# A change to a kernel

A Trainium2 kernel in raw Bass. Each change is traced through the code before it is run; then its result is given, and at the end why.

## The inputs

From the reference program:

~~~python
kernel_name = 'mk_lm_tower_d1_tok_ids1024_r4_7cb979'
~~~

The reference program's inputs, by name, type and shape:

~~~text
x: int32 [32, 128]
L0_tok_level_emb: float32 [32, 256]
L0_attn_w_in: float32 [512, 256]
L0_attn_b_in: float32 [512]
L0_attn_w_dt: float32 [256, 256]
L0_attn_b_dt: float32 [256]
L0_attn_A_log: float32 [256, 16]
L0_attn_w_B: float32 [16, 256]
L0_attn_b_B: float32 [16]
L0_attn_w_C: float32 [16, 256]
L0_attn_b_C: float32 [16]
L0_attn_D: float32 [256]
L0_attn_w_out: float32 [256, 256]
L0_attn_b_out: float32 [256]
L0_attn_gamma: float32 [256]
L0_attn_beta: float32 [256]
L0_ffn_router_w: float32 [8, 256]
L0_ffn_w1: float32 [8, 256, 1024]
L0_ffn_w2: float32 [8, 1024, 256]
~~~

## The kernel

This version passes the check below. Parts that the changes do not touch are left out, as marked.

~~~python
import concourse.bass as bass
from concourse import mybir
from contextlib import ExitStack
BATCH, SEQ = 32, 128
NTOK = BATCH * SEQ
LEVELS = 32
HID = 256
STATE = 16
FFN = 1024
EXPERTS = 8
TOPK = 2
CAP = max(1, int(1.25 * NTOK / EXPERTS * TOPK))
TOK_SCALE = 0.15
EPS = 1e-5
P = 128
GCH = P // STATE
GROUPS = HID // GCH
CHUNK = 512
NCHUNK = NTOK // CHUNK
TILES = CHUNK // P
COPIES = 4 * LEVELS
COMBOS = 3 * LEVELS
PAIRS = CHUNK // 2
PG = GROUPS // 2
NPAIR = NTOK // 2
TAB_UP = 8.0
ARG_UP = 256.0
ARG_MAX = 240.0
TT = 256
REGION = TOPK * CAP
DUMMY_ROW = EXPERTS * REGION
FR = 3
FTILES = (TOPK * NTOK + EXPERTS * (TT - 1)) // TT
NROWS = DUMMY_ROW + TT
XW = HID + EXPERTS + 1
INIT_PARTS = 9
DROP = 1.0e6
X_UP = 16.0
W_UP = 64.0
H_UP = 16.0
def channel_order():
    order = []
    for half in range(2):
        for row in range(P):
            strip, block, e = row // 32, (row % 32) // GCH, row % GCH
            order.append(half * P + (4 * block + strip) * GCH + e)
    return order
def program(nc, x_tok, level_emb, w_inT, b_in, w_dtT, b_dt, a_log, w_BT, b_B, w_CT, b_C, d_skip,
            w_outT, b_out, gamma, beta, router_wT, w1, w2, out):
    f32, bf16, f16, i32 = mybir.dt.float32, mybir.dt.bfloat16, mybir.dt.float16, mybir.dt.int32
    ALU, ACT, AX = mybir.AluOpType, mybir.ActivationFunctionType, mybir.AxisListType
    ctx = ExitStack()
    with ctx:
        def sb(name, shape, dt=f32):
            return ctx.enter_context(nc.sbuf_tensor(name, shape, dt))
        def ps(name, shape, dt=f32):
            return ctx.enter_context(nc.psum_tensor(name, shape, dt))
        def sem(name):
            return ctx.enter_context(nc.semaphore(name))
        level_dram = nc.dram_tensor("level_scratch", [2, BATCH, SEQ // 2], f16, kind="Internal").ap()
        code_dram = nc.dram_tensor("code_scratch", [BATCH, SEQ // 2], f16, kind="Internal").ap()
        rows_dram = nc.dram_tensor("dispatch_rows", [NROWS, XW], f32, kind="Internal").ap()
        WSEC = 2 * FFN
        weights = sb("weights", [P, EXPERTS * 4 * WSEC], f16)
        W1H, W1L, W2H, W2L = range(4)
        def wsec(e, which, at, n):
            return weights[:, bass.ds((e * 4 + which) * WSEC + at, n)]
        scratch = weights[:, 4 * 4 * WSEC:].bitcast(f32)
        T_N = HID * STATE
# ... lines 70 to 72 left out
        QUARTERS = 4
        QN, QG = T_N // QUARTERS, PG // QUARTERS
# ... lines 75 to 87 left out
        def part(phase, n, dt=f32):
            words = n if dt in (f32, i32) else n // 2
            at = used[phase]
            used[phase] += words
            assert used[phase] <= arena_n
            a = arena[:, at:at + words]
            return a if dt == f32 else a.bitcast(dt)
        SC, SDX, SCB, SZ, SRB, SHB = [0] + [P + k * HID for k in range(5)]
        NSMALL = P + 5 * HID
        SMALL_AT = (0, SDX, SZ, NSMALL)
# ... lines 98 to 107 left out
        ARING, CRING = 4, 4
# ... lines 109 to 116 left out
        PIECE = FFN // 2
        PIECES = 8
# ... lines 119 to 126 left out
        SEGS = 2 * CHUNK // SEQ
        def segs(t):
            return t.rearrange("p (s k) -> p s k", s=SEGS)
        def slot_of(n, at_first, later):
            return n % at_first if n < PG else n % later
        def last_user(n, at_first, later):
            mine = slot_of(n, at_first, later)
            return next((m for m in range(n - 1, -1, -1) if slot_of(m, at_first, later) == mine), None)
        def ring_slot(n):
            return ring[slot_of(n, RING0, RING)]
        def even_part(n):
            return ring_slot(n)[:, 0:CHUNK]
        def odd_part(n):
            return ring_slot(n)[:, CHUNK:]
        def both_parts(n, j):
            return ring_slot(n).rearrange("p (two q k) -> p two q k", two=2, q=2)[:, :, j, :]
        def aslot(n):
            return a_slots[slot_of(n, ARING0, ARING)]
        def caslot(n):
            return ca_slots[slot_of(n, CRING0, CRING)]
        rows4 = sb("rows4", [P, TILES, HID])
        x2T = [x.rearrange("p (j c t) -> p j c t", j=2, c=2) for x in (spare[:, 1536:2048], spare[:, 2048:2560])]
        payload = [sb("payload", [P, TILES, XW]), spare[:, 0:TILES * XW].rearrange("p (j w) -> p j w", j=TILES)]
        x_hi = [pay[:, :, 0:HID].bitcast(f16)[:, :, 0:HID] for pay in payload]
# ... lines 151 to 161 left out
        wo = sb("wo", [P, 2, HID])
        rw = sb("rw", [P, 2, EXPERTS])
        segmask = sb("segmask", [P, TILES * EXPERTS])
        row_base = sb("row_base", [P, EXPERTS])
# ... lines 166 to 171 left out
        def tmp(parts, *dims):
            n = 1
            for d in dims:
                n *= d
            at = pro_at[0]
            pro_at[0] += n
            assert pro_at[0] <= 2 * WSEC
            return pro[0:parts, at:at + n]
# ... lines 180 to 188 left out
        NP = HID + 2 * STATE
# ... lines 190 to 209 left out
        NE = EXPERTS
# ... lines 211 to 228 left out
        REGION_TILES = REGION // TT
        FIRST_LATE = 3
        LATE_PER_STEP = 4
        STARTS = [0] * FIRST_LATE + [PIECES // LATE_PER_STEP * k + 6 for k in range(EXPERTS - FIRST_LATE)]
        PEELED = 5
        LEAST_TILES = FR * PEELED + 3
        MAX_TILES = FTILES + STARTS[-1]
        FT = -(-MAX_TILES // FR) * FR + FR
# ... lines 237 to 241 left out
        def row(n):
            at = row_at[0]
            row_at[0] += n
            assert row_at[0] <= 2 * CHUNK
            return v_sb[0:1, at:at + n]
# ... lines 247 to 249 left out
        cnt, n8, nt, ntc, begin, steps_ = row(2 * NE), row(NE), row(NE), row(NE), row(NE), row(NE)
        ex, bel, rw1, rw2 = row(FT), row(FT), row(FT), row(FT)
        real, ex2 = row(FT), row(FT)
        tile_expert = sb("tile_expert", [1, FT], i32)
        tile_row = sb("tile_row", [1, FT], i32)
        tile_count = sb("tile_count", [1, 1], i32)
        tgate = [part(1, 2) for k in range(FR)]
        gate = [part(1, 2) for k in range(FR)]
        tok_i = [part(1, 2, i32) for k in range(FR)]
        bank = [ps(f"bank{k}", [P, CHUNK]) for k in range(4)]
        zbank = bank[0]
        misc = ps("misc", [P, CHUNK])
        abank, cbank, bbank = bank[0], bank[1:3], [bank[3], misc]
        ybank = ps("ybank", [P, CHUNK])
        pre = ps("pre", [P, TILES * HID])
        xTp16 = misc[:, :].bitcast(f16).rearrange("p (l c t) -> p l c t", l=2, c=2)
        def item_bank(kind, n, k):
            return bbank[b_at[kind, n, k] % 2]
        def logit_bank(cp):
            return item_bank("L", cp, 0)[:, 0:TILES * NE].rearrange("p (j e) -> p j e", e=NE)
        def count_bank(cp):
            return item_bank("N", cp, 0)[:, 0:2 * P].rearrange("p (k f) -> p k f", k=2)[:, :, 0:TILES * 2 * NE]
        yb = [ybank, pre[:, 0:CHUNK], pre[:, CHUNK:2 * CHUNK]]
        ld_tok, ld_emb, ld_w, ld_p, ld_a, ld_d, ld_g = [sem(f"ld_{k}") for k in ("tok", "emb", "w", "p", "a", "d", "g")]
        consts = sem("consts")
        consts2 = sem("consts2")
        rows_init = sem("rows_init")
        vstep = sem("vstep")
        lev_out, lev_back = sem("lev_out"), sem("lev_back")
        p_var, p_std, p_x0, p_x0T, p_x0Ts, p_xs, p_x, p_z, p_xsT, p_xsTs, p_dbc, p_abs, p_exp = [
            sem(f"p_{k}") for k in ("var", "std", "x0", "x0T", "x0Ts", "xs", "x", "z", "xsT", "xsTs", "dbc", "abs", "exp")]
        p_zc, p_ez, p_eA, p_dtx, p_shift, p_before, p_hot, onehot_ready = [
            sem(f"p_{k}") for k in ("zc", "ez", "eA", "dtx", "shift", "before", "hot", "onehot")]
        ident_ready = sem("ident_ready")
        q_arg, q_decay, q_val, q_hi, q_own, q_before, q_bval, q_bhi, s_val, s_hi = [
            sem(f"q_{k}") for k in ("arg", "decay", "val", "hi", "own", "before", "bval", "bhi", "sval", "shi")]
        slots_clear = sem("slots_clear")
        ac_ready, b_table_ready, s_ready, small_pool = sem("ac_ready"), sem("b_table"), sem("s_ready"), sem("small_pool")
        a_ready, a_copied, ca_ready, ca_copied = sem("a_ready"), sem("a_copied"), sem("ca_ready"), sem("ca_copied")
        b_ready, scan_done, sum_done, v_done = sem("b_ready"), sem("scan_done"), sem("sum_done"), sem("v_done")
        even_v, even_p, odd_p = sem("even_v"), sem("even_p"), sem("odd_p")
        pre_ready, hb_ready, var1, std1, t1_ready, h_ready = [
            sem(k) for k in ("pre_ready", "hb_ready", "var1", "std1", "t1_ready", "h_ready")]
        var2, std2, nrm2, x2_ready, hi_ready, logit_taken = [
            sem(k) for k in ("var2", "std2", "nrm2", "x2_ready", "hi_ready", "logit_taken")]
        hot_ready, cnt_taken, route_done, h_stored = [
            sem(k) for k in ("hot_ready", "cnt_taken", "route_done", "h_stored")]
        scattered = [sem(f"scattered{k}") for k in range(2)]
        w_loaded = [sem(f"w_loaded{k}") for k in range(4)]
        w_hi, w_lo = sem("w_hi"), sem("w_lo")
        tiles_ready, scan_phase_over = sem("tiles_ready"), sem("scan_phase_over")
        f_in = [sem(f"f_in{k}") for k in range(FR)]
        f_tp, f_xT, f_h, f_g, f_hi, f_lo, f_y, f_tg, f_gate, f_meta, f_ys, f_out = [
            sem(f"f_{k}") for k in ("tp", "xT", "h", "g", "hi", "lo", "y", "tg", "gate", "meta", "ys", "out")]
        STEPS = (NCHUNK + 3) * PG
        NG = NCHUNK * PG
        T_SUM = 4
        L_STEP, N_STEP = 41, 45
        AFTER_A = (("C", 0, 0), ("Z", 9, 0), ("Z", 15, 1), ("T", 39, 0), ("T", 40, 1))
        AFTER_B = (("L", L_STEP, 0), ("N", N_STEP, 0))
        def after_decay(n):
            return [(kind, (n - at) // PG, k) for kind, at, k in AFTER_A
                    if (n - at) % PG == 0 and 0 <= (n - at) // PG < NCHUNK]
        def after_input(n):
            return [(kind, (n - at) // PG, k) for kind, at, k in AFTER_B
                    if (n - at) % PG == 0 and 0 <= (n - at) // PG < NCHUNK]
        A_ORDER = [item for n in range(STEPS) for item in ([("A", n, 0)] if n < NG else []) + after_decay(n)]
        B_ORDER = [("B", 0, 0)] + [item for n in range(STEPS)
                                   for item in ([("B", n + 1, 0)] if n + 1 < NG else []) + after_input(n)]
        a_at = {item: k for k, item in enumerate(A_ORDER)}
        b_at = {item: k for k, item in enumerate(B_ORDER)}
        VEC_EVEN = [4, 9, 14]
        POOL_EVEN = [g for g in range(PG) if g not in VEC_EVEN]
        def evens(group_list, n):
            c, g = divmod(n, PG)
            return len(group_list) * c + sum(1 for k in group_list if k < g)
        S_GATE, S_STATS1, S_GAMMA, S_H = (23, 7), (12, 14, 16, 18), 19, 26
        S_STATS2, S_NORM2, S_LOW = 28, 35, 46
        S_CHOOSE, S_PLACE = 2 * (L_STEP - PG) + 3, 2 * (N_STEP - PG) + 3
        A_STD1, A_STD2, A_NORM2, A_HIGH = 23, 34, 39, 42
        T_PROJECT, T_BASE = (9, 11, 13, 15), 23
        EARLY_CHUNKS = 6
        PER_CHUNK = FIRST_LATE * PIECES // EARLY_CHUNKS
        def piece_slot(k):
            return 4 + 7 * k
        def early_pieces(c):
            return [PER_CHUNK * (c - 1) + k for k in range(PER_CHUNK)] if 1 <= c <= EARLY_CHUNKS else []
        def late_pieces(i):
            t = FIRST_LATE * PIECES + LATE_PER_STEP * i
            return list(range(t, min(t + LATE_PER_STEP, EXPERTS * PIECES)))
        def pieces_before(i):
            return PIECES * sum(1 for s_ in STARTS if s_ <= i)
        def piece_stage(t):
            if t < FIRST_LATE * PIECES:
                return stage[:, (t % 2) * PIECE:(t % 2 + 1) * PIECE]
            return late_stage[t % 4]
        def wait(eng, s, n):
            if not isinstance(n, int) or n > 0:
                eng.wait_ge(s, n)
        def chunks(body):
            for c in range(NCHUNK + 3):
                body(c, c < NCHUNK, 1 <= c <= NCHUNK, 2 <= c <= NCHUNK + 1)
        def tile_steps(eng, *parts):
            count = eng.value_load(tile_count[0:1, 0:1], min_val=LEAST_TILES, max_val=MAX_TILES)
            for i in range(FR * PEELED):
                for part_, _ in parts:
                    part_(i // FR, i % FR)
            with eng.Fori(PEELED, -(-MAX_TILES // FR)) as m:
                for u in range(FR):
                    for part_, tiles_ahead in parts:
                        with eng.If(count > FR * m + u + tiles_ahead):
                            part_(m, u)
                        eng.end_ifs()
        def ahead(m, u, k):
            return FR * (m + (u + k) // FR) + (u + k) % FR, (u + k) % FR, m + (u + k) // FR
        block = ctx.enter_context(nc.Block())
        @block.sync
        def _(sp_):
# ... lines 368 to 389 left out
            dma(wo[:, :, :], w_outT.rearrange("(c p) n -> p c n", p=P)).then_inc(ld_g, 16)
            dma(rw[:, :, :], router_wT.rearrange("(c p) n -> p c n", p=P)).then_inc(ld_g, 16)
            sp_.wait_ge(lev_out, 32)
            dma(lev_all.rearrange("p two k -> p (two k)"),
# ... lines 394 to 402 left out
            def load_piece(t):
                early = t < FIRST_LATE * PIECES
                wait(sp_, w_lo, t - 1 if early else t - 3)
                e, k = divmod(t, PIECES)
                dst = piece_stage(t)
                if k < 4:
                    src = w1[bass.ds(e, 1), (k // 2) * P:(k // 2 + 1) * P, (k % 2) * PIECE:(k % 2 + 1) * PIECE]
                    dma(dst, src.rearrange("e p n -> p (e n)")).then_inc(w_loaded[t % 4], 16)
                else:
                    src = w2[bass.ds(e, 1), (k - 4) * 2 * P:(k - 3) * 2 * P, :].rearrange("e (j p) n -> p (e j) n", p=P)
                    dma(dst.rearrange("p (j n) -> p j n", j=2), src).then_inc(w_loaded[t % 4], 16)
            def store_h(cp):
                sp_.wait_ge(h_ready, TILES * cp + TILES)
                rows = out[bass.ds(cp * CHUNK, CHUNK), :].rearrange("(j p) n -> p j n", p=P)
                dma(rows, rows4[:, :, :]).then_inc(h_stored, 16)
            def body(c, main, prev, prev2):
                for q in range(GROUPS):
                    if main:
                        for k, t in enumerate(early_pieces(c)):
                            if q == max(piece_slot(k - 1), 0):
                                load_piece(t)
                    if prev and q == S_H + 1:
                        store_h(c - 1)
            chunks(body)
            for k in range(2):
                sp_.wait_ge(scattered[k], 16 * TILES * NCHUNK)
            sp_.wait_ge(tiles_ready, 1)
            sp_.wait_ge(scan_phase_over, 3)
            def load_x(i, s, first):
                if not first:
                    sp_.wait_ge(f_tp, i - FR + 1)
                    sp_.wait_ge(f_meta, i - FR + 1)
                row = sp_.value_load(tile_row[0:1, bass.ds(i, 1)], min_val=0, max_val=DUMMY_ROW)
                dma(x_in[s], rows_dram[bass.ds(row, TT), :].rearrange("(s p) w -> p s w", p=P)).then_inc(f_in[s], 16)
# ... lines 437 to 440 left out
            def step(m, u):
                load_x(FR * (m + 1) + u, u, False)
                if isinstance(m, int):
                    for t in late_pieces(FR * m + u + 1):
                        load_piece(t)
            tile_steps(sp_, (step, 2))
        @block.gpsimd
        def _(pool):
            g = nc.gpsimd
            n = [0]
            def link(ins):
                ins.then_inc(consts, 1)
                n[0] += 1
                pool.wait_ge(consts, n[0])
            def diag(t, last=False):
                link(g.memset(t[:, :], 0.0))
                link(g.affine_select(out=t[:, :], in_=t[:, :], compare_op=ALU.not_equal, fill=1.0, base=0,
                                     pattern=[[-1, P]], channel_multiplier=1))
# ... lines 459 to 510 left out
            DQ = QN // STATE
            def input_own(k):
                pool.wait_ge(p_dtx, 1)
                wait(pool, q_bval, k)
                g.tensor_tensor(b_own.rearrange(grid, n=STATE),
                                tmps[3][0:COMBOS, k * DQ:(k + 1) * DQ].unsqueeze(2).to_broadcast([COMBOS, DQ, STATE]),
                                dbc[0:COMBOS, HID:HID + STATE].unsqueeze(1).to_broadcast([COMBOS, DQ, STATE]),
                                ALU.mult).then_inc(q_own, 1)
# ... lines 519 to 525 left out
            def mul_even(c, g_):
                n_ = PG * c + g_
                pool.wait_ge(scan_done, n_ + 1)
                pool.wait_ge(ca_copied, n_ + 1)
                g.tensor_tensor(segs(even_part(n_))[:, :, 1:], segs(odd_part(n_))[:, :, 0:SEQ // 2 - 1],
                                segs(caslot(n_))[:, :, 1:], ALU.mult).then_inc(even_p, 1)
            def clear_later_slots():
                pool.wait_ge(ac_ready, QUARTERS)
                pool.wait_ge(b_table_ready, QUARTERS)
                pool.wait_ge(onehot_ready, 8)
                for k in range(RING0, RING):
                    g.memset(segs(ring[k][:, 0:CHUNK])[:, :, 0:1], 0.0)
                for k in range(ARING0, ARING):
                    g.memset(segs(a_slots[k])[:, :, 0:1], 0.0)
                pool.drain().then_inc(slots_clear, 1)
            def mul_odd(c, g_):
                n_ = PG * c + g_
                pool.wait_ge(scan_done, n_ + 1)
                if g_ == 0:
                    pool.wait_ge(a_copied, a_at["C", c, 0] + 1)
                if g_ in VEC_EVEN:
                    pool.wait_ge(even_v, evens(VEC_EVEN, n_) + 1)
                else:
                    pool.wait_ge(even_p, evens(POOL_EVEN, n_) + 1)
                pair = odd_part(n_).rearrange("p (q k) -> p q k", q=2)
                g.tensor_tensor(pair, pair, c_sb[c % 2].unsqueeze(1).to_broadcast([P, 2, PAIRS]), ALU.mult).then_inc(odd_p, 1)
            def send(cp, j, k):
                if j == 0 and k == 0:
                    pool.wait_ge(route_done, cp + 1)
                    pool.wait_ge(rows_init, 16 * (2 * INIT_PARTS + 1))
                g.indirect_dma_start(
                    out=rows_dram, out_offset=bass.IndirectOffsetOnAxis(slot_i[cp % 2][:, j, k:k + 1], 0),
                    in_=payload[cp % 2][:, j, :], in_offset=None, bounds_check=last_row,
                    oob_is_err=False).then_inc(scattered[cp % 2], 16)
            def body(c, main, prev, prev2):
                pairs = [(j, k) for j in range(TILES) for k in range(TOPK)]
                for g_ in range(PG):
                    if main:
                        if c == 0 and g_ == PG - 1:
                            clear_later_slots()
                        if g_ in POOL_EVEN:
                            mul_even(c, g_)
                        mul_odd(c, g_)
                        if c == 0 and g_ in (3, 7):
                            input_own(g_ // QG + 2)
                    if c >= 3 and g_ % 2 == 1:
                        send(c - 3, *pairs.pop(0))
            chunks(body)
            def step(m, u):
# ... lines 575 to 579 left out
                pool.reg_add(sums_sent, sums_sent, 32)
                pool.wait_ge(h_stored, 16 * NCHUNK)
                for k in range(2):
                    g.indirect_dma_start(
# ... lines 584 to 588 left out
            for k in range(2):
                pool.wait_ge(scattered[k], 16 * TILES * NCHUNK)
            pool.wait_ge(f_out, sums_sent)
        @block.scalar
        def _(act):
            A = nc.scalar.activation
# ... lines 595 to 602 left out
            LOW = slice(2 * LEVELS, COPIES)
            def decay_quarter(k):
                act.wait_ge(q_arg, k + 1)
                wait(act, q_val, k - 1)
                wait(act, q_bval, k - 1)
                A(decay[k % 2], ac_val[k % 2], ACT.Exp, scale=-1.0 / ARG_UP).then_inc(q_decay, 1)
            def high_quarter(k):
                act.wait_ge(q_val, k + 1)
                wait(act, ac_ready, k)
                A(ac_hi, ac_val[k % 2], ACT.Copy).then_inc(q_hi, 1)
            def high_input(k):
                act.wait_ge(q_bval, k + 1)
                A(bh_table[:, k * QN:(k + 1) * QN], b_val[k % 2], ACT.Copy).then_inc(q_bhi, 1)
            def high_small(k):
                act.wait_ge(s_val, k + 1)
                if k:
                    act.wait_ge(small_pool, 4)
                cols = slice(SMALL_AT[k], SMALL_AT[k + 1])
                A(small_h[LOW, cols], small[LOW, cols], ACT.Copy).then_inc(s_hi, 1)
# ... lines 622 to 638 left out
            def decay_a(c, g):
                n_ = PG * c + g
                act.wait_ge(a_ready, a_at["A", n_, 0] + 1)
                if n_ == PG:
                    act.wait_ge(slots_clear, 1)
                before = last_user(n_, ARING0, ARING)
                if before is not None:
                    act.wait_ge(scan_done, before + 1)
                A(segs(aslot(n_))[:, :, 1:], segs(abank[:, :])[:, :, 1:], ACT.Exp, scale=-1.0 / ARG_UP).then_inc(a_copied, 1)
            def copy_ca(c, g):
                n_ = PG * c + g
                act.wait_ge(ca_ready, n_ + 1)
                before = last_user(n_, CRING0, CRING)
                if before is not None:
                    if before % PG in VEC_EVEN:
                        act.wait_ge(even_v, evens(VEC_EVEN, before) + 1)
                    else:
                        act.wait_ge(even_p, evens(POOL_EVEN, before) + 1)
                A(caslot(n_), cbank[n_ % 2][:, :], ACT.Copy).then_inc(ca_copied, 1)
            def copy_c(c):
                wait(act, odd_p, PG * (c - 1))
                act.wait_ge(a_ready, a_at["C", c, 0] + 1)
                A(c_sb[c % 2], abank[:, 0:PAIRS], ACT.Copy).then_inc(a_copied, 1)
            def copy_z(c, half):
                act.wait_ge(a_ready, a_at["Z", c, half] + 1)
                wait(act, v_done, 2 * c + half)
                A(z_sb, abank[:, :], ACT.Copy, scale=1.0 / (TAB_UP * TAB_UP)).then_inc(a_copied, 1)
            def copy_turned(cp, k):
                act.wait_ge(a_ready, a_at["T", cp, k] + 1)
                if cp:
                    act.wait_ge(b_ready, b_at["L", cp - 1, 0] + 1)
                A(x2T[k], abank[:, :].rearrange("p (j c t) -> p j c t", j=2, c=2), ACT.Copy).then_inc(a_copied, 1)
            def weight_hi(t):
                act.wait_ge(w_loaded[t % 4], 16 * (t // 4 + 1))
                e, k = divmod(t, PIECES)
                which, at = (W1H, k * PIECE) if k < 4 else (W2H, (k - 4) * PIECE)
                A(wsec(e, which, at, PIECE), piece_stage(t), ACT.Copy, scale=W_UP).then_inc(w_hi, 1)
# ... lines 676 to 717 left out
            chunks(body)
            act.wait_ge(sum_done, 8 * NCHUNK)
            act.drain().then_inc(scan_phase_over, 1)
            A(nrm[:, 1, :], nrm[:, 0, :], ACT.Gelu)
            act.wait_ge(scan_phase_over, 3)
            def take_x(i, s, m):
                act.wait_ge(f_in[s], 16 * (m + 1))
                e = act.value_load(tile_expert[0:1, bass.ds(i, 1)], min_val=0, max_val=NE - 1)
                wait(act, f_gate, i - FR + 1)
                A(tgate[s][:, :].unsqueeze(2), x_in[s][:, :, bass.ds(HID + e, 1)], ACT.Tanh, scale=0.5).then_inc(f_tg, 1)
                act.wait_ge(f_tp, i + 1)
                wait(act, f_h, 4 * (i - FR + 1))
                A(x_T[s], xTp16, ACT.Copy).then_inc(f_xT, 1)
            def activate(i, s):
                for b in range(4):
                    act.wait_ge(f_h, 4 * i + b + 1)
                    wait(act, f_lo, 4 * (i - 1) + b + 1)
                    A(g_sb[b], bank[b][:, :], ACT.Gelu, scale=1.0 / (X_UP * W_UP)).then_inc(f_g, 1)
                    act.wait_ge(f_g, 4 * i + b + 1)
                    if b == 0:
                        wait(act, f_y, i - FR + 1)
                    A(h_hi[s][:, 2 * b:2 * b + 2, :], g_sb[b].rearrange("p (j t) -> p j t", j=2), ACT.Copy,
                      scale=H_UP).then_inc(f_hi, 1)
# ... lines 741 to 744 left out
            def step(m, u):
                i1, s1, _ = ahead(m, u, 1)
                i2, s2, m2 = ahead(m, u, 2)
                activate(i1, s1)
                take_x(i2, s2, m2)
                if isinstance(m, int):
                    for t in late_pieces(FR * m + u):
                        weight_hi(t)
            tile_steps(act, (step, 1))
        @block.vector
        def _(dve):
            v = nc.vector
            n = [0]
            def done(ins):
                ins.then_inc(vstep, 1)
                n[0] += 1
            def after():
                dve.wait_ge(vstep, n[0])
            def link(ins):
                done(ins)
                after()
# ... lines 766 to 826 left out
            DQ = QN // STATE
            LOW = slice(2 * LEVELS, COPIES)
            def decay_argument(k):
                wait(dve, q_hi, k - 1)
                link(v.tensor_tensor(ac_val[k % 2].rearrange(grid, n=STATE),
                                     expA[:, k * QN:(k + 1) * QN].rearrange(grid, n=STATE),
                                     dt_up[:, k * DQ:(k + 1) * DQ].unsqueeze(2).to_broadcast([COPIES, DQ, STATE]), ALU.mult))
                v.tensor_scalar(ac_val[k % 2], ac_val[k % 2], ARG_UP * ARG_MAX, None, ALU.min).then_inc(q_arg, 1)
            def decay_out(k):
                dve.wait_ge(q_decay, k + 1)
                v.tensor_tensor(ac_val[k % 2][LOW, :].rearrange(grid, n=STATE), decay[k % 2][LOW, :].rearrange(grid, n=STATE),
                                c_up[LOW, :].unsqueeze(1).to_broadcast([2 * LEVELS, DQ, STATE]), ALU.mult).then_inc(q_val, 1)
            def ac_to_table(k):
                dve.wait_ge(q_hi, k + 1)
                v.scalar_tensor_tensor(ac_table[:, k * QN:(k + 1) * QN], ac_hi, low_copy[:, :], ac_val[k % 2], ALU.mult,
                                       ALU.add).then_inc(ac_ready, 1)
            def input_before(k):
                wait(dve, q_bhi, k - 1)
                done(v.tensor_tensor(b_val[k % 2].rearrange(grid, n=STATE),
                                     before_q[:, k * DQ:(k + 1) * DQ].unsqueeze(2).to_broadcast([COMBOS, DQ, STATE]),
                                     before_q[:, HID:HID + STATE].unsqueeze(1).to_broadcast([COMBOS, DQ, STATE]), ALU.mult))
            def input_decayed(k):
                dve.wait_ge(q_decay, k + 1)
                after()
                done(v.tensor_tensor(b_val[k % 2], b_val[k % 2], decay[k % 2][0:COMBOS, :], ALU.mult))
            def input_pair(k):
                dve.wait_ge(q_own, k + 1)
                after()
                v.tensor_tensor(b_val[k % 2], b_val[k % 2], b_own, ALU.add).then_inc(q_bval, 1)
            def input_to_table(k):
                dve.wait_ge(q_bhi, k + 1)
                cols = slice(k * QN, (k + 1) * QN)
                v.tensor_tensor(bl_table[:, cols], b_val[k % 2], bh_table[:, cols], ALU.subtract).then_inc(b_table_ready, 1)
            def small_to_table(k):
                dve.wait_ge(s_hi, k + 1)
                cols = slice(SMALL_AT[k], SMALL_AT[k + 1])
                v.scalar_tensor_tensor(small_table[:, cols], small_h[LOW, cols], low_copy[LOW, :], small[LOW, cols], ALU.mult,
                                       ALU.add).then_inc(s_ready, 1)
            def set_marks(part_):
                ks = slice(0, PAIRS) if part_ == 0 else slice(PAIRS, NPAIR)
                UP = slice(0, 2 * LEVELS)
                done(v.tensor_scalar(two_marks[:, ks], lev_all[UP, 1, ks], lvl_id[UP, :], None, ALU.is_equal))
                for two in range(2):
                    v.tensor_scalar(split_marks[:, two, ks], lev_all[LOW, two, ks], lvl_id[LOW, :], None,
                                    ALU.is_equal).then_inc(onehot_ready, 1)
                v.tensor_scalar(pair_marks[:, ks], code_all[:, ks], pair_id[:, :], None, ALU.is_equal).then_inc(onehot_ready, 1)
                after()
                v.scalar_tensor_tensor(two_marks[:, ks], lev_all[UP, 0, ks], lvl_id[UP, :], two_marks[:, ks], ALU.is_equal,
                                       ALU.add).then_inc(onehot_ready, 1)
            def table_op(q):
                k, at = q // 8 + 1, q % 8
                if k < QUARTERS:
# ... lines 879 to 888 left out
                    if at == 5:
                        input_to_table(k)
                    if at == 6 and k + 1 < QUARTERS:
                        decay_argument(k + 1)
                if q == 3:
# ... lines 894 to 936 left out
            def scan(c, g):
                n_ = PG * c + g
                dve.wait_ge(a_copied, a_at["A", n_, 0] + 1)
                dve.wait_ge(b_ready, b_at["B", n_, 0] + 1)
                before = last_user(n_, RING0, RING)
                if before is not None:
                    dve.wait_ge(sum_done, before // 2 + 1)
                v.tensor_tensor_scan(odd_part(n_), aslot(n_), item_bank("B", n_, 0)[:, :], 0.0, ALU.mult, ALU.add).then_inc(scan_done, 1)
            def mul_even(c, g):
                n_ = PG * c + g
                dve.wait_ge(scan_done, n_ + 1)
                dve.wait_ge(ca_copied, n_ + 1)
                v.tensor_tensor(segs(even_part(n_))[:, :, 1:], segs(caslot(n_))[:, :, 1:],
                                segs(odd_part(n_))[:, :, 0:SEQ // 2 - 1], ALU.mult).then_inc(even_v, 1)
            def gate_z(c, half):
                dve.wait_ge(sum_done, 8 * c + 4 * half + 4)
                dve.wait_ge(a_copied, a_at["Z", c, half] + 1)
                wait(dve, pre_ready, 4 * c)
                halves = "p (two k) -> p two k"
                v.tensor_tensor(v_sb[:, half * CHUNK:(half + 1) * CHUNK].rearrange("p (k two) -> p two k", two=2),
                                ybank[:, :].rearrange(halves, two=2), z_sb.rearrange(halves, two=2), ALU.mult).then_inc(v_done, 1)
            def weight_lo(t):
                dve.wait_ge(w_hi, t + 1)
                e, k = divmod(t, PIECES)
                hi, lo, at = (W1H, W1L, k * PIECE) if k < 4 else (W2H, W2L, (k - 4) * PIECE)
                v.scalar_tensor_tensor(wsec(e, lo, at, PIECE), piece_stage(t), W_UP, wsec(e, hi, at, PIECE), ALU.mult,
                                       ALU.subtract).then_inc(w_lo, 1)
            def stats(src, j):
                done(v.bn_stats(bn6[:, j, :], src))
            def aggregate():
                after()
                done(v.tensor_copy(carried[:, :], bn6[:, 0, 0:1]))
                for j in range(TILES):
                    done(v.bn_aggr(mv[:, j, :], bn6[:, j, :]))
            def variance(ready):
                after()
                v.tensor_scalar(nrm[:, 0, :], mv[:, :, 1], EPS, None, ALU.add).then_inc(ready, 1)
            def end_op(cp, q):
# ... lines 975 to 980 left out
                if q in (S_GAMMA, S_GAMMA + 1):
                    if q == S_GAMMA:
                        if cp:
                            dve.wait_ge(a_ready, a_at["T", cp - 1, 1] + 1)
                        after()
                    for j in range(2 * (q - S_GAMMA), 2 * (q - S_GAMMA) + 2):
# ... lines 987 to 1019 left out
            def first_max(src, k, i):
                m = top[:, k, :]
                if i == 0:
                    done(v.tensor_reduce(m, src, AX.X, ALU.max))
                elif i == 1:
                    done(v.tensor_tensor(eq[:, :, :], src, m.unsqueeze(2).to_broadcast([P, TILES, NE]), ALU.is_ge))
                elif i == 2:
                    done(v.tensor_tensor_scan(cs[:, :], segmask[:, :], eq[:, :, :].rearrange("p j e -> p (j e)"), 0.0,
                                              ALU.mult, ALU.add))
                else:
                    return v.scalar_tensor_tensor(hot[:, :, k, :], cs[:, :].rearrange("p (j e) -> p j e", e=NE), 1.0,
                                                  eq[:, :, :], ALU.is_equal, ALU.mult)
            def choose(cp, i):
                if i == 0:
                    dve.wait_ge(b_ready, b_at["L", cp, 0] + 1)
                    v.tensor_copy(lg[:, :, :], logit_bank(cp)).then_inc(logit_taken, 1)
                    return
                if i == 1:
# ... lines 1038 to 1059 left out
            CHOOSE_STEPS, PLACE_STEPS = 13, 12
            def place(cp, i):
                flat = "p j k e -> p j (k e)"
                if i == 0:
                    dve.wait_ge(b_ready, b_at["N", cp, 0] + 1)
                    v.tensor_copy(counts[:, :, :], count_bank(cp)).then_inc(cnt_taken, 1)
                    return
# ... lines 1067 to 1096 left out
            def routing(cp, q, odd):
                i = 2 * (q - S_CHOOSE) + odd
                if 0 <= i < CHOOSE_STEPS:
                    choose(cp, i)
                i = 2 * (q - S_PLACE) + odd
                if 0 <= i < PLACE_STEPS:
                    place(cp, i)
            def body(c, main, prev, prev2):
                for q in range(GROUPS):
                    if main and q % 2 == 0:
                        scan(c, q // 2)
                    if prev:
# ... lines 1109 to 1113 left out
                    if main:
                        if q % 2 == 1 and q // 2 in VEC_EVEN:
                            mul_even(c, q // 2)
                        if q == S_GATE[0]:
# ... lines 1118 to 1161 left out
            def low_half(i, s):
                for b in range(4):
                    dve.wait_ge(f_hi, 4 * i + b + 1)
                    if b == 0:
                        wait(dve, f_y, i - FR + 1)
                    pair = "p (j t) -> p j t"
                    v.scalar_tensor_tensor(h_lo[s][:, 2 * b:2 * b + 2, :], g_sb[b].rearrange(pair, j=2), H_UP,
                                           h_hi[s][:, 2 * b:2 * b + 2, :], ALU.mult, ALU.subtract).then_inc(f_lo, 1)
            def meta(i, s, m):
                back = 0.5 / (H_UP * W_UP)
                dve.wait_ge(f_tg, i + 1)
                wait(dve, f_ys, i - FR + 1)
                v.tensor_scalar(gate[s][:, :], tgate[s][:, :], back, back, ALU.mult, ALU.add).then_inc(f_gate, 1)
                dve.wait_ge(f_in[s], 16 * (m + 1))
                wait(dve, f_out, 32 * (i - FR + 1))
                v.tensor_copy(tok_i[s][:, :].unsqueeze(2), x_in[s][:, :, XW - 1:XW].bitcast(i32)).then_inc(f_meta, 1)
            def evacuate(i, s):
                dve.wait_ge(f_y, i + 1)
                dve.wait_ge(f_gate, i + 1)
                wait(dve, f_out, 32 * (i - FR + 1))
                last = None
                for k in range(2):
                    last = v.tensor_scalar(y_sb[s][:, k, :], yb[s][:, k * HID:(k + 1) * HID], gate[s][:, k:k + 1], None,
                                           ALU.mult)
                last.then_inc(f_ys, 1)
# ... lines 1187 to 1189 left out
            def next_tiles(m, u):
                i1, s1, _ = ahead(m, u, 1)
                i2, s2, m2 = ahead(m, u, 2)
                low_half(i1, s1)
                meta(i2, s2, m2)
            def this_tile(m, u):
                i, s, _ = ahead(m, u, 0)
                evacuate(i, s)
                if isinstance(m, int):
                    for t in late_pieces(FR * m + u):
                        weight_lo(t)
            tile_steps(dve, (next_tiles, 1), (this_tile, 0))
        @block.tensor
        def _(pe):
            mm = nc.tensor.matmul
            pe.wait_ge(ident_ready, 1)
            pe.wait_ge(p_x0, 1)
# ... lines 1207 to 1212 left out
            for k in range(2):
                last = mm(ybank[0:COPIES, 0:HID], rowsT[:, k, :], pro_w[:, k, 0:HID], start=(k == 0), stop=(k == 1))
            last.then_inc(p_xs, 1)
            for k in range(2):
                last = mm(zbank[0:COPIES, 0:HID], rowsT[:, k, :], pro_w[:, k, HID:], start=(k == 0), stop=(k == 1))
            last.then_inc(p_z, 1)
            pe.wait_ge(p_x, 1)
# ... lines 1220 to 1225 left out
            for k in range(2):
                last = mm(ybank[0:COPIES, 0:NP], rowsT[:, k, :], pro_p[:, k, :], start=(k == 0), stop=(k == 1))
            last.then_inc(p_dbc, 1)
            pe.wait_ge(consts2, 1)
            pe.wait_ge(p_dtx, 1)
            mm(bank[1][0:COMBOS, 0:HID], shift, tmps[3][0:LEVELS, :], start=True, stop=True)
            mm(bank[1][0:COMBOS, HID:HID + STATE], shift, dbc[0:LEVELS, HID:HID + STATE], start=True, stop=True).then_inc(p_shift, 1)
            UP, LOW = slice(0, 2 * LEVELS), slice(2 * LEVELS, COPIES)
            def pairs_of(c):
                return slice(c * PAIRS, (c + 1) * PAIRS)
            def tile_cols(c, j):
                return token_marks[:, c * CHUNK + j * P:c * CHUNK + (j + 1) * P]
            def small_cols(at, n):
                return small_table[:, at:at + n]
            def expand_ac(c, g):
                n_ = PG * c + g
                wait(pe, a_copied, a_at["A", n_, 0])
                wait(pe, ca_copied, n_ - 1)
                if g == 0 and c < 2:
                    pe.wait_ge(onehot_ready, 4 * (c + 1))
                if c == 0 and g % QG == 0:
                    pe.wait_ge(ac_ready, g // QG + 1)
                for j in range(2):
                    cols = slice((2 * g + j) * P, (2 * g + j + 1) * P)
                    half = slice(j * PAIRS, (j + 1) * PAIRS)
                    a_last = mm(abank[:, half], ac_table[UP, cols], two_marks[:, pairs_of(c)], start=True, stop=True)
                    c_last = mm(cbank[n_ % 2][:, half], ac_table[LOW, cols], split_marks[:, 0, pairs_of(c)], start=True, stop=True)
                    if j == 1:
                        a_last.then_inc(a_ready, 1)
                        c_last.then_inc(ca_ready, 1)
            def expand_c(c):
                if c == 0:
                    pe.wait_ge(s_ready, 1)
                wait(pe, a_copied, a_at["C", c, 0])
                mm(abank[:, 0:PAIRS], small_cols(SC, P), split_marks[:, 1, pairs_of(c)], start=True, stop=True).then_inc(a_ready, 1)
            def expand_z(c, half):
                if c == 0:
                    pe.wait_ge(s_ready, 3)
                wait(pe, a_copied, a_at["Z", c, half])
                mm(abank[:, :], small_cols(SZ + half * P, P), split_marks[:, :, pairs_of(c)], start=True, stop=True).then_inc(a_ready, 1)
            def bank_free(kind, n, k):
                at = b_at[kind, n, k]
                if at >= 2:
                    kind, n, k = B_ORDER[at - 2]
                    if kind == "B":
                        pe.wait_ge(scan_done, n + 1)
                    elif kind == "L":
                        pe.wait_ge(logit_taken, n + 1)
                    else:
                        pe.wait_ge(cnt_taken, n + 1)
            def expand_b(c, g):
                n_ = PG * c + g
                if c == 0 and g % QG == 0:
                    pe.wait_ge(b_table_ready, g // QG + 1)
                bank_free("B", n_, 0)
                for j in range(2):
                    cols = slice((2 * g + j) * P, (2 * g + j + 1) * P)
                    o = item_bank("B", n_, 0)[:, j * PAIRS:(j + 1) * PAIRS]
                    mm(o, bh_table[:, cols], pair_marks[:, pairs_of(c)], start=True, stop=False)
                    last = mm(o, bl_table[:, cols], pair_marks[:, pairs_of(c)], start=False, stop=True)
                last.then_inc(b_ready, 1)
            def sum_states(c, b):
                half, blk = b // 4, b % 4
                if blk == 0:
                    if c == 0 and b == 0:
                        pe.wait_ge(s_ready, 2)
                    wait(pe, v_done, 2 * c + half)
                    mm(ybank[:, :], small_cols(SDX + half * P, P), split_marks[:, :, pairs_of(c)], start=True, stop=False)
                    mm(ybank[:, 0:PAIRS], small_cols(SCB + half * P, P), split_marks[:, 0, pairs_of(c)], start=False, stop=False)
                g0 = PG * c + 2 * b
                pe.wait_ge(odd_p, g0 + 2)
                pe.wait_ge(even_p, evens(POOL_EVEN, g0 + 2))
                wait(pe, even_v, evens(VEC_EVEN, g0 + 2))
                for m in range(4):
                    last = mm(ybank[32 * m:32 * m + 32, :], sel[:, blk, :], both_parts(g0 + m // 2, m % 2), start=False,
                              stop=(blk == 3))
                last.then_inc(sum_done, 1)
            def project_out(cp, j):
                if j == 0:
                    pe.wait_ge(v_done, 2 * cp + 2)
                    wait(pe, h_ready, TILES * cp)
                o = pre[:, j * HID:(j + 1) * HID]
                for half in range(2):
                    at = half * CHUNK + j * P
                    mm(o, v_sb[:, at:at + P], wo[:, half, :], start=(half == 0), stop=False)
                mm(o, tile_cols(cp, j), small_cols(SRB, HID), start=False, stop=True).then_inc(pre_ready, 1)
            def row_base_terms(cp):
                pe.wait_ge(t1_ready, TILES * cp + TILES)
                for j in range(TILES):
                    last = mm(pre[:, j * HID:(j + 1) * HID], tile_cols(cp, j), small_cols(SHB, HID), start=True, stop=True)
                last.then_inc(hb_ready, 1)
            def turn_x2(cp, part_):
                wait(pe, a_copied, a_at["T", cp, part_])
                pe.wait_ge(x2_ready, TILES * cp + 2 * part_ + 2)
                for j in range(2):
                    for k in range(2):
                        at = j * HID + k * P
                        last = nc.tensor.transpose(abank[:, at:at + P], rows4[:, 2 * part_ + j, k * P:(k + 1) * P], ident[:, :])
                last.then_inc(a_ready, 1)
            def logits(cp):
                bank_free("L", cp, 0)
                pe.wait_ge(a_copied, a_at["T", cp, 1] + 1)
                for j in range(TILES):
                    for k in range(2):
                        last = mm(logit_bank(cp)[:, j, :], x2T[j // 2][:, j % 2, k, :], rw[:, k, :], start=(k == 0), stop=(k == 1))
                last.then_inc(b_ready, 1)
            def count_pairs(cp):
                bank_free("N", cp, 0)
                pe.wait_ge(hot_ready, cp + 1)
                oh = hot[:, :, :, :].rearrange("p j k e -> p (j k e)")
                mm(count_bank(cp)[:, 0, :], tri[:, :], oh, start=True, stop=True)
                mm(count_bank(cp)[:, 1, :], ones[:, :], oh, start=True, stop=True).then_inc(b_ready, 1)
            def body(c, main, prev, prev2):
                if prev and not prev2:
                    pe.wait_ge(ld_g, 48)
                for q in range(GROUPS):
                    g, odd = divmod(q, 2)
                    if prev:
                        for j in range(TILES):
                            if q == T_PROJECT[j]:
                                project_out(c - 1, j)
                        if q == T_BASE:
                            row_base_terms(c - 1)
                    if odd:
                        continue
                    n_ = PG * c + g
                    sums = main and g >= T_SUM and g % 2 == 0
                    if n_ == 0:
                        expand_ac(0, 0)
                        expand_c(0)
                        expand_ac(0, 1)
                        expand_b(0, 0)
                    if sums and c == 0:
                        sum_states(c, (g - T_SUM) // 2)
                    if n_ + 1 < NG:
                        expand_b(*divmod(n_ + 1, PG))
                    if n_ + 2 < NG:
                        expand_ac(*divmod(n_ + 2, PG))
                    for kind, cp, k in after_decay(n_ + 2):
                        if kind == "C":
                            expand_c(cp)
                        elif kind == "Z":
                            expand_z(cp, k)
                        else:
                            turn_x2(cp, k)
                    for kind, cp, k in after_input(n_):
                        if kind == "L":
                            logits(cp)
                        else:
                            count_pairs(cp)
                    if sums and c > 0:
                        sum_states(c, (g - T_SUM) // 2)
                    if prev and g < T_SUM and g % 2 == 0:
                        sum_states(c - 1, (g + PG - T_SUM) // 2)
            chunks(body)
            pe.drain().then_inc(scan_phase_over, 1)
            pe.wait_ge(scan_phase_over, 3)
            pe.wait_ge(tiles_ready, 1)
            pe.wait_ge(w_lo, pieces_before(0))
            def expert_of(i):
                return pe.value_load(tile_expert[0:1, bass.ds(i, 1)], min_val=0, max_val=NE - 1)
            def turn_rows(i, s, m):
                pe.wait_ge(f_in[s], 16 * (m + 1))
                wait(pe, f_xT, i)
                for k in range(2):
                    halves = x_in[s][:, k, 0:HID].bitcast(f16)
                    for l in range(2):
                        for c in range(2):
                            last = nc.tensor.transpose(xTp16[:, l, c, k * P:(k + 1) * P],
                                                       halves[:, l * HID + c * P:l * HID + (c + 1) * P], ident16[:, :])
                last.then_inc(f_tp, 1)
            def first_product(i, s):
                e = expert_of(i)
                pe.wait_ge(f_xT, i + 1)
                for j in range(8):
                    b = j // 2
                    if j % 2 == 0:
                        wait(pe, f_g, 4 * (i - 1) + b + 1)
                    o = bank[b][:, (j % 2) * TT:(j % 2 + 1) * TT]
                    for c in range(2):
                        at = c * FFN + j * P
                        wh, wl = wsec(e, W1H, at, P), wsec(e, W1L, at, P)
                        mm(o, wh, x_T[s][:, 0, c, :], start=(c == 0), stop=False)
                        mm(o, wh, x_T[s][:, 1, c, :], start=False, stop=False)
                        last = mm(o, wl, x_T[s][:, 0, c, :], start=False, stop=(c == 1))
                    if j % 2 == 1:
                        last.then_inc(f_h, 1)
            def second_product(i, s):
                e = expert_of(i)
                pe.wait_ge(f_lo, 4 * i + 4)
                wait(pe, f_ys, i - FR + 1)
                for k in range(2):
                    o = yb[s][:, k * HID:(k + 1) * HID]
                    for j in range(8):
                        hh, hl = h_hi[s][:, j, k * P:(k + 1) * P], h_lo[s][:, j, k * P:(k + 1) * P]
                        wh, wl = wsec(e, W2H, j * HID, HID), wsec(e, W2L, j * HID, HID)
                        mm(o, hh, wh, start=(j == 0), stop=False)
                        mm(o, hh, wl, start=False, stop=False)
                        last = mm(o, hl, wh, start=False, stop=(j == 7))
                last.then_inc(f_y, 1)
            turn_rows(0, 0, 0)
            first_product(0, 0)
            turn_rows(1, 1, 0)
            def next_tiles(m, u):
                i1, s1, _ = ahead(m, u, 1)
                i2, s2, m2 = ahead(m, u, 2)
                pe.wait_ge(w_lo, pieces_before(i1) if isinstance(m, int) else PIECES * EXPERTS)
                first_product(i1, s1)
                turn_rows(i2, s2, m2)
            def this_tile(m, u):
                i, s, _ = ahead(m, u, 0)
                second_product(i, s)
            tile_steps(pe, (next_tiles, 1), (this_tile, 0))
def kernel(**inputs):
# ... lines 1440 to 1457 left out
    for name, value in laid.items():
        value = np.ascontiguousarray(value)
        arrays[f"in_{name}"] = value
        args.append(nc.dram_tensor(f"in_{name}", value.shape, mybir.dt.from_np(value.dtype), kind="ExternalInput").ap())
    out = nc.dram_tensor("out_0", (NTOK + TT, HID), mybir.dt.float32, kind="ExternalOutput").ap()
# ... lines 1463 to 1466 left out
~~~

## The check

Each version is built for the chip and then run in the instruction-level simulator with its race detector on. The run must end, and the outputs must be finite and agree with the reference within bounds. A version can fail by a data race, a semaphore race, a deadlock, NaN or inf, wrong values, a read of memory that it has not written, or a refusal by the build. The simulator fills memory that was never written with NaN and refuses most reads of bytes that still belong to an earlier tile.

## Change 1, to the kernel above

~~~diff
--- before.py
+++ after.py
@@ -304,7 +304,7 @@
         STEPS = (NCHUNK + 3) * PG
         NG = NCHUNK * PG
         T_SUM = 4
-        L_STEP, N_STEP = 41, 45
+        L_STEP, N_STEP = 40, 45
         AFTER_A = (("C", 0, 0), ("Z", 9, 0), ("Z", 15, 1), ("T", 39, 0), ("T", 40, 1))
         AFTER_B = (("L", L_STEP, 0), ("N", N_STEP, 0))
         def after_decay(n):
@@ -1322,13 +1322,15 @@
                         at = j * HID + k * P
                         last = nc.tensor.transpose(abank[:, at:at + P], rows4[:, 2 * part_ + j, k * P:(k + 1) * P], ident[:, :])
                 last.then_inc(a_ready, 1)
-            def logits(cp):
-                bank_free("L", cp, 0)
-                pe.wait_ge(a_copied, a_at["T", cp, 1] + 1)
-                for j in range(TILES):
+            def logits(cp, part_):
+                if part_ == 0:
+                    bank_free("L", cp, 0)
+                pe.wait_ge(a_copied, a_at["T", cp, part_] + 1)
+                for j in (2 * part_, 2 * part_ + 1):
                     for k in range(2):
-                        last = mm(logit_bank(cp)[:, j, :], x2T[j // 2][:, j % 2, k, :], rw[:, k, :], start=(k == 0), stop=(k == 1))
-                last.then_inc(b_ready, 1)
+                        last = mm(logit_bank(cp)[:, j, :], x2T[part_][:, j % 2, k, :], rw[:, k, :], start=(k == 0), stop=(k == 1))
+                if part_ == 1:
+                    last.then_inc(b_ready, 1)
             def count_pairs(cp):
                 bank_free("N", cp, 0)
                 pe.wait_ge(hot_ready, cp + 1)
@@ -1370,9 +1372,11 @@
                             turn_x2(cp, k)
                     for kind, cp, k in after_input(n_):
                         if kind == "L":
-                            logits(cp)
+                            logits(cp, 0)
                         else:
                             count_pairs(cp)
+                    if n_ % PG == (L_STEP + 1) % PG and 0 <= (n_ - L_STEP) // PG < NCHUNK:
+                        logits((n_ - L_STEP) // PG, 1)
                     if sums and c > 0:
                         sum_states(c, (g - T_SUM) // 2)
                     if prev and g < T_SUM and g % 2 == 0:
~~~

### Trace

1. The hunks, in order.
 - `L_STEP, N_STEP = 40, 45`: moves item "L" one step earlier in `AFTER_B`. This changes `after_input`, `B_ORDER`, `b_at`, the parity of `bbank` for L, and `S_CHOOSE`.
 - `logits(cp, part_)`: splits eight matmuls into two calls. It touches `logit_bank(cp)` in `bbank`, `x2T[0]` and `x2T[1]`, `rw`, the waits on `a_copied`, and the increment of `b_ready` (only in part 1).
 - PE `body`: calls part 0 from `after_input(n_)` and part 1 one step later, under a modulo condition.

2. Constants. GCH = 128/16 = 8, GROUPS = 256/8 = 32, PG = 16, NCHUNK = 8, NG = 128, STEPS = 176. `S_CHOOSE = 2 * (L_STEP - PG) + 3` goes from 53 to 51. `S_PLACE` stays at 61. Choose has 13 steps at two per q, so it now covers q = 51 to 57 and still ends before place begins at 61.

3. Does part 1 run exactly once for each chunk? The condition is `n_ % PG == (L_STEP + 1) % PG`, that is n_ % 16 == 9, with 0 <= (n_ - 40)//16 < 8.
 - n_ = 9 gives -2 and n_ = 25 gives -1, so neither calls it.
 - n_ = 41 gives cp 0, n_ = 89 gives cp 3, and n_ = 153 gives cp 7.
 - n_ = 169 gives 8 and is excluded.
 Part 0 runs at n_ = 40, 56, ..., 152, and all of these lie below 176. Eight pairs, each in the right order.

4. Are the operands of part 0 ready at n_ = 40? T part 0 is at step 39 and is issued by `after_decay(n_ + 2)` at n_ = 37; T part 1 is issued at n_ = 38. Part 0 waits for `a_copied` at `a_at["T", cp, 0] + 1` and reads only `x2T[0]`. Part 1 waits for T part 1 and reads only `x2T[1]`. Each `copy_turned(cp, k)` writes `x2T[k]` and increments `a_copied`. The expression `x2T[j // 2]` equals `x2T[part_]` for j in (2*part_, 2*part_+1). The reads are covered, provided ACT makes its copies in `A_ORDER`; the body of that loop is left out.

5. Are accumulation groups mixed in one bank? Each (j) group opens and closes within its k loop. Between parts 0 and 1, PE runs `expand_b` for the next group, which goes to the other `bbank`, and `expand_ac`, which goes to `abank` and `cbank`. The first matmul of part 1 clears written-bits of the bank, not the data, so columns j = 0 and 1 keep their values. No open group is harmed.

6. Positions in `B_ORDER`, for cp = 0. At n = 40 the list holds ("B", 41), then ("L", 0). At n = 41 it holds ("B", 42). With b_at["B", 41] = K - 1, it follows that b_at["L", 0] = K and b_at["B", 42] = K + 1. Counting to be concrete: B 0..41 are 42 items, and no other L or N falls before (N is at 45), so K = 42, and B42 has position 43. L lies in bbank[42 % 2] = bank[3], B42 in misc, and B43 (position 44) in bank[3] again.

7. Does the order of the increments of `b_ready` still match these positions? PE program order is now:
 - n_ = 40: `expand_b` of 41 (b_ready becomes 42), `expand_ac` of 42, `logits(0, 0)` with no increment.
 - n_ = 41: `expand_b` of 42 (b_ready becomes 43), `expand_ac` of 43, `logits(0, 1)` (b_ready becomes 44).
 The table promises that 43 means L and 44 means B42. In the code 43 means B42 and 44 means L. The two have swapped.

8. What does each consumer do with the swapped values? `scan` for n = 42 waits for `b_at["B", 42, 0] + 1` = 44. That now waits for B42 and also logits part 1, later than needed but safe. `choose(0, 0)` executes `dve.wait_ge(b_ready, b_at["L", cp, 0] + 1)`, which is 43, and then `v.tensor_copy(lg[:, :, :], logit_bank(cp))`. The value 43 arrives when B42 is done. Part 1, which writes columns j = 2 and 3 of the same bank, is issued after it on PE.

9. Could something else on the Vector queue hold that copy until part 1 has finished? The scheduling of `routing` in DVE `body` is left out in part, but `S_CHOOSE` = 51 in the frame of chunk cp + 1 is n = 16 + 25 = 41, odd half. In that frame the copy falls between `scan` of 41 at q = 50 and `scan` of 42 at q = 52. Only the later scan waits for 44. If the left-out code placed the copy after scan 42 it would be covered, but then B43 placement would not matter; the name and formula of `S_CHOOSE` put it before.

10. Is there ordering from the PE side? B42 waits by `bank_free` for the item at position 41, which is B41, so for `scan_done` 42. PE therefore issues B42 only after scan 41 has finished. After B42 it still has to pass `expand_ac` of 43, with four matmuls and waits on `a_copied` and `ca_copied`, before it reaches part 1. DVE meanwhile needs only the completion of B42. `logits(cp, 1)` has no wait on `logit_taken`, so neither side orders the write and the read. `bank_free("B", 43, 0)` waits for `logit_taken`, which comes too late to matter.

11. What follows at that place? VectorE reads bank[3] while TensorE has not written columns 2 and 3, or is writing them. The Trainium skill's page on PSUM states that two engines on one bank and quadrant at once is a collision and must be guarded by semaphore per bank. The four-column copy covers all 128 partitions, so all quadrants overlap. If the copy wins outright, it takes old scan input as logits, and routing for half of the tokens of the chunk would be wrong.

12. Which chunks? A swap needs a B item at n = 42 + 16cp below 128: cp = 0 to 5. For cp = 6 and 7 no B item stands between the parts, and the wait at K + 1 is right.

13. Is a deadlock possible first? Scan 42 needs 44, so part 1, which needs the T part 1 copy on ACT. That copy depends on `a_ready` of T part 1, issued at n_ = 38, and, for later chunks, on `b_ready` of the previous L, long since reached. `choose` is satisfied at 43. No cycle appears in the printed lines. As for `copy_turned` of cp + 1 overwriting `x2T[1]` after the early value: it also waits for `a_ready` of a transpose issued on PE after the previous part 1, and the Trainium skill says matmuls complete in program order, so that reuse is ordered.

14. Is it instead a semaphore race? Every increment of `b_ready` in question comes from PE matmuls, which complete in program order, so the value sequence is determined. The fault is that the number waited for belongs to another item, which leaves two accesses to one bank unordered. Nothing in shapes or spaces grows, so the build has no reason to refuse.

15. Weighing. The split moved L's increment behind that of B42 while `b_at` still places L before it. The copy in `choose` is then released before logits part 1. The first failure expected is the race detector's report on the logit bank at cp = 0, between the VectorE copy and the TensorE write. Wrong routing would follow if it went unreported. The forecast is a data race.

Verdict before the run: it fails with a data race (chance of passing: 4 in 100).

### Result

The version failed with a data race.

~~~text
PsumBankConflict: PSUM bank conflict (core 0): DVE READ(bank3) and the earlier PE WRITE(bank3) both use PSUM bank 3, partitions 0-31, and nothing orders them: the earlier instruction is PE instruction #498 and engine DVE is only synchronized with PE instructions through #490.
Prior Instruction I-6952 :  PE Matmult out=[dt.float32@bank3_set+24:[[512, 128], [1, 8]]] in=[dt.float32@rw_set+8:[[16, 128], [1, 8]], dt.float32@weights_set+20352:[[32768, 128], [1, 128]]] start_tensor_calc=False stop_tensor_calc=True tile_size=(128, 128) tile_position=(0, 0)  update:S[b_ready]++1
Current Instruction I-4303 : DVE TensorCopy wait:S[b_ready]>=43 out=[dt.float32@lg_set:[[32, 128], [1, 32]]] in=[dt.float32@bank3_set:[[512, 128], [1, 32]]]  update:S[logit_taken]++1
~~~

## Trying a fix

Step 7 found it: the DVE TensorCopy with b_ready >= 43 is `choose(0, 0)`, released by B42, while PE instruction #498 is a matmul of `logits(0, 1)` in bank3, beyond #490. Part 1 must increment `b_ready` before `expand_b` of 42.

~~~diff
--- before.py
+++ after.py
@@ -1360,4 +1360,6 @@
                     if sums and c == 0:
                         sum_states(c, (g - T_SUM) // 2)
+                    if n_ % PG == (L_STEP + 1) % PG and 0 <= (n_ - L_STEP) // PG < NCHUNK:
+                        logits((n_ - L_STEP) // PG, 1)
                     if n_ + 1 < NG:
                         expand_b(*divmod(n_ + 1, PG))
@@ -1376,6 +1378,4 @@
                         else:
                             count_pairs(cp)
-                    if n_ % PG == (L_STEP + 1) % PG and 0 <= (n_ - L_STEP) // PG < NCHUNK:
-                        logits((n_ - L_STEP) // PG, 1)
                     if sums and c > 0:
                         sum_states(c, (g - T_SUM) // 2)
~~~

At n_ = 41 part 1 now makes `b_ready` 43 and B42 makes it 44, as `b_at` says, for `choose`, `scan` and `copy_turned` alike. Its wait for T part 1 was already covered by `expand_ac` of 42, so no new cycle appears. The main risk is the earlier `S_CHOOSE`, whose middle steps and neighbours are partly left out; they likely tolerate the shift. Chance of passing: 87 in 100.

The patched version passed the check.

The run confirms that the restored order passes; it was not run on a chip. The patch cures the fault and keeps the split and the earlier L. It gives up B 42 and `expand_ac` of 43 between the parts. "Part 1 must increment" is too strong: a wait of `choose` for B 42's count as well, up to cp 5, would also order the copy. That left-out `choose` steps "likely tolerate the shift" was a guess; the pass showed no fault there.

## Why change 1 failed

The rule comes from the code: a wait for `b_at[item] + 1` covers the item only if PE makes that item's increment of `b_ready` no later than its place in `B_ORDER`; keeping the order of the table guarantees this for every item. Before the change one `logits` call, made where `after_input` names L, held all eight matmuls and the increment.

A chip would be harmed (not run): the copy can read tiles 2 and 3 stale, and the Trainium skill's page on PSUM says that colliding reads mostly return wrong data.

The trace in hindsight. The forecast of the trace was right. Steps 6 to 8 decided it, and the runs bear them out. Step 11 is false in "The four-column copy": `lg` and the operand `[1, 32]` hold 32 columns, four tiles of eight experts. Its "columns 2 and 3" are likewise tiles 2 and 3, which are columns 16 to 31. Step 5 is incomplete: at `n_ = 40` PE also runs `sum_states(2, 2)` between the two parts, but it writes `ybank`, so the conclusion stands. Recounted and sound: the swap for cp 0 to 5, since 42 + 80 = 122 is below 128 and 138 is not, and the step 3 trips. Step 9 guessed the copy's place on the Vector queue from `S_CHOOSE`, with part of `body` left out; the message settles that nothing there ordered it. Step 4 assumed that ACT keeps `A_ORDER`; its loop is left out. The trace named no second fault, and the patched version showed none.

To carry over. When work is split or moved on an engine whose semaphore counts are looked up in an order table such as `B_ORDER`, list the increments in issued order and compare each with the table position that its waiter uses.
